# A change to a kernel

A Trainium2 kernel in raw Bass. Each change is traced through the code before it is run; then its result is given, and at the end why.

## The inputs

The reference program's inputs, by name, type and shape:

~~~text
x: float32 [8, 64, 512]
ctx_1024: float32 [8, 1601, 512]
mask_BxS2_bk0: bool [8, 1601]
L0_xattn_kv_gate: float32 []
L0_xattn_gamma_media: float32 [512]
L0_xattn_beta_media: float32 [512]
L0_xattn_gamma_lat: float32 [512]
L0_xattn_beta_lat: float32 [512]
L0_xattn_Wq: float32 [512, 512]
L0_xattn_Wk: float32 [512, 512]
L0_xattn_Wv: float32 [512, 512]
L0_xattn_Wout: float32 [512, 512]
L0_ffn_shared_w1: float32 [2048, 512]
L0_ffn_shared_w2: float32 [512, 2048]
L0_ffn_experts_w1: float32 [8, 2048, 512]
L0_ffn_experts_w2: float32 [8, 512, 2048]
L0_ffn_gate_w: float32 [8, 512]
~~~

## The kernel

This version passes the check below. Parts that the changes do not touch are left out, as marked.

~~~python
from contextlib import ExitStack
import concourse.bass as bass
from concourse import mybir
F32 = mybir.dt.float32
F16 = mybir.dt.float16
U8 = mybir.dt.uint8
U32 = mybir.dt.uint32
I32 = mybir.dt.int32
ALU = mybir.AluOpType
ACT = mybir.ActivationFunctionType
AX = mybir.AxisListType
P = 128
EPS = 1e-5
WEIGHT_SCALE = 256.0
UNSCALE = 1.0 / WEIGHT_SCALE
MASKED = -1e30
LOWEST = -3.0e38
def perceiver_kernel(nc, x, ctx_in, mask, kv_gate, gamma_media, beta_media, gamma_media_cols, gamma_lat, beta_lat,
                     wq, wk_t, wv, wout, w1, w2, gate_w_t, kv_latents, out):
    B, NQ, D = x.shape
    F = ctx_in.shape[1]
    HEADS = 8
    DH = D // HEADS
    DT = D // P
    TOK = B * NQ
    TT = TOK // P
    HQ_TILES = HEADS * NQ // P
    SCALE = float(DH) ** -0.5
    FULL = F // P
    REM = F - FULL * P
    MT = FULL + 1
    KT = MT + 1
    LAT = MT
    KEYS = F + NQ
    CHUNKS = 4
    CH = 416
    LAST = KEYS - (CHUNKS - 1) * CH
    LAST_MEDIA = LAST - NQ
# ... lines 39 to 41 left out
    with es:
        def keep(name, shape, dt):
            return es.enter_context(nc.sbuf_tensor(name, shape, dt))
        def sb(name, shape, dt):
            return first_half.enter_context(nc.sbuf_tensor(name, shape, dt))
        def sem(name):
            return es.enter_context(nc.semaphore(name))
# ... lines 49 to 72 left out
        half = sb("minus_half", [P, MT], F32)
# ... lines 74 to 82 left out
        spare = sb("spare", [P, 1 + HQ_TILES * CHUNKS], F32)
        pool_spare = sb("pool_spare", [P, 1], F32)
        psim = [first_half.enter_context(nc.psum_tensor(f"p_sim{i}", [P, 512], F32)) for i in range(CHUNKS)]
        ptp = [first_half.enter_context(nc.psum_tensor(f"p_tp{i}", [P, 512], F32)) for i in range(2)]
        pum = first_half.enter_context(nc.psum_tensor("p_u_media", [P, 512], F32))
        pul = first_half.enter_context(nc.psum_tensor("p_u_latent", [P, 512], F32))
# ... lines 89 to 115 left out
        AFTER = [{3: [("P", 0, 2)], 7: [("P", 0, 3)]},
# ... lines 117 to 123 left out
        ROUNDS = 24
        PREP = [("x", i) for i in range(14)] + [("q", i) for i in range(4)]
        NPREP = len(PREP)
        def kept(rounds, last):
            return [r for r in rounds if not (last and r[0] in "xq")]
        def cells(t, last, tiles=range(KT)):
            return kept([r for k in tiles for r in AFTER[t].get(k, [])], last)
        def media_bank(t):
            return psim[3] if t == HQ_TILES - 1 else pum
        def rows(k):
            return P if k < FULL else (REM if k == FULL else NQ)
        block = first_half.enter_context(nc.Block())
        @block.sync
        def _(sp):
            sp.dma_start(xres[:], x.rearrange("b n d -> (b n) d").rearrange("(t p) d -> p t d", p=P)).then_inc(s_xin, 16)
            sp.dma_start(wq_f, wq.rearrange("(t p) n -> p t n", p=P)).then_inc(s_wq, 16)
            sp.dma_start(wk_f, wk_t.rearrange("(t p) n -> p t n", p=P)).then_inc(s_wk, 16)
            sp.dma_start(wv_f, wv.rearrange("(t p) n -> p t n", p=P)).then_inc(s_wv, 16)
            sp.wait_ge(s_lat, 2 * TT)
            sp.dma_start(kv_latents.rearrange("(t p) d -> p t d", p=P), kvl).then_inc(s_kvst, 16)
            sp.wait_ge(s_kvst, 16)
            def load_batch(b, first):
                if first:
                    sp.wait_ge(s_whi, 3)
                    sp.wait_ge(s_wlo, 3)
                    sp.wait_ge(s_bk, 1)
                else:
                    sp.wait_ge(s_nh, KT * b)
                    sp.wait_ge(s_nl, KT * b)
                    sp.wait_ge(s_mf, b)
                bs = bass.ds(b, 1) if not isinstance(b, int) else slice(b, b + 1)
                sp.dma_start(xs[:, 0:FULL, :], ctx_in[bs, 0:FULL * P, :].rearrange("o (t p) d -> p (o t) d", p=P)).then_inc(s_ctx, 16)
                sp.dma_start(xs[0:REM, FULL, :], ctx_in[bs, FULL * P:F, :].rearrange("o p d -> (o p) d")).then_inc(s_ctx, 16)
                sp.dma_start(xs[0:NQ, LAT, :], kv_latents.rearrange("(b n) d -> b n d", n=NQ)[bs, :, :].rearrange("o p d -> (o p) d")).then_inc(s_ctx, 16)
                sp.dma_start(mask_u8[:, :], mask[bs, :].broadcast_to((P, F))).then_inc(s_mk, 16)
            load_batch(0, True)
            with sp.Fori(1, B) as b:
                load_batch(b, False)
        @block.gpsimd
        def _(pool):
            pool.dma_start(gl_bc, gamma_lat.broadcast_to((P, D))).then_inc(s_aff, 16)
            pool.dma_start(bl_bc, beta_lat.broadcast_to((P, D))).then_inc(s_aff, 16)
            pool.dma_start(gm_bc[:], gamma_media.broadcast_to((P, D))).then_inc(s_aff, 16)
            pool.dma_start(bm_bc[:], beta_media.broadcast_to((P, D))).then_inc(s_aff, 16)
            pool.dma_start(gm_col[:], gamma_media_cols).then_inc(s_aff, 16)
            pool.dma_start(gate_c[:], kv_gate.broadcast_to((P, 1))).then_inc(s_aff, 16)
            pool.memset(ident[:], 0.0).then_inc(s_id, 1)
            pool.memset(masked[:], MASKED).then_inc(s_half, 1)
            pool.memset(half[:], -0.5).then_inc(s_half, 1)
            pool.wait_ge(s_id, 1)
            pool.affine_select(out=ident[:], in_=ident[:], compare_op=ALU.not_equal, fill=1.0, base=0,
                               pattern=[[-1, P]], channel_multiplier=1).then_inc(s_id, 1)
            pool.wait_ge(s_half, 2)
            for n in range(2):
                pool.wait_ge(s_st, 3 * (n + 1))
                pool.tensor_tensor(rstd[:, 0:TT], mv[:, 0:TT, 1], half[:, 0:TT], ALU.pow).then_inc(s_rs, 1)
            def media_rstd(n):
                pool.wait_ge(s_ve, n)
                pool.tensor_tensor(rstd[:], mv[:, :, 1], half[:], ALU.pow).then_inc(s_rd, 1)
            def mask_bias(b1):
                pool.wait_ge(s_mk, b1 * 16)
                pool.tensor_tensor(pool_spare[:], masked[:], masked[:], ALU.add)
                pool.tensor_copy(mask_f[:], mask_u8[:]).then_inc(s_mc, 1)
                pool.wait_ge(s_mc, b1)
                pool.tensor_tensor(mask_f[:], mask_f[:], masked[:, 0:1].broadcast_to((P, F)), ALU.mult).then_inc(s_mf, 1)
            media_rstd(1)
            mask_bias(1)
            with pool.Fori(1, B) as b:
                media_rstd(b + 1)
                pool.wait_ge(s_sfree, CHUNKS * HQ_TILES * b)
                mask_bias(b + 1)
        @block.scalar
        def _(act):
            def split_hi(out_, in_, scale=1.0):
                return act.activation(out_, in_, ACT.Copy, scale=scale)
# ... lines 199 to 253 left out
            def exponentials(t, b):
                act.wait_ge(s_rm, 4 * (HQ_TILES * b + t) + 4)
                pr = probs[t % 2]
                act.activation(pr[:, 0:F], pr[:, 0:F], ACT.Exp, bias=rmax[:, t % 2, 3:4],
                               accum_out=rsum[:, t % 2, 0:1])
                act.activation(pr[:, F:KEYS], pr[:, F:KEYS], ACT.Exp, bias=rmax[:, t % 2, 2:3],
                               accum_out=rsum[:, t % 2, 1:2]).then_inc(s_exp, 1)
            for r in PREP:
                take(r, 0)
            def row_high(b, first):
                act.wait_ge(s_norm, MT * (b + 1))
                act.wait_ge(s_ctx, 48 * (b + 1))
                if not first:
                    act.wait_ge(s_pv, HQ_TILES * b)
                for k in range(KT):
                    n = NQ if k == LAT else P
                    split_hi(xn[0][0:n, k, :], xs[0:n, k, :]).then_inc(s_nh, 1)
# ... lines 271 to 299 left out
        def _(dve):
            def split_lo(out_, in_, hi, scale=1.0):
                return dve.scalar_tensor_tensor(out_, in_, scale, hi, ALU.mult, ALU.subtract)
# ... lines 303 to 306 left out
            for rep, src in ((0, xres), (1, lat)):
# ... lines 308 to 316 left out
                dve.wait_ge(s_st, 3 * rep + 2)
                dve.tensor_scalar(mv[:, 0:TT, 1], mv[:, 0:TT, 1], EPS, None, ALU.add).then_inc(s_st, 1)
                dve.wait_ge(s_rs, rep + 1)
                for t in range(TT):
# ... lines 321 to 328 left out
            for t in range(TT):
                dve.tensor_tensor(lat[:, t, :], lat[:, t, :], bl_bc, ALU.add).then_inc(s_lat, 1)
            dve.wait_ge(s_lat, TT)
            for t in range(TT):
                dve.tensor_scalar(kvl[:, t, :], lat[:, t, :], gate_c[:, 0:1], None, ALU.mult).then_inc(s_lat, 1)
            for n, (w, f) in enumerate(((wqs, wq_f), (wk, wk_f), (wvs, wv_f))):
                dve.wait_ge(s_whi, n + 1)
# ... lines 336 to 344 left out
            dve.memset(xs[:, FULL:KT, :], 0.0).then_inc(s_bt, 1)
            dve.tensor_tensor(bkh[1][:], bk[:], bkh[0][:], ALU.subtract).then_inc(s_bk, 1)
            for dt in range(DT):
                dve.wait_ge(s_lhi, dt + 1)
# ... lines 349 to 357 left out
            dve.wait_ge(s_qb, 1)
            dve.tensor_scalar(qb_all[:], psim[0][:, 0:B * HQ_TILES], SCALE, None, ALU.mult).then_inc(s_qbs, 1)
            dve.wait_ge(s_qbs, 1)
            def media_stats(b1, tiles):
# ... lines 362 to 373 left out
                dve.wait_ge(s_bs, 2 * b1)
                dve.tensor_scalar(mv[:, :, 1], mv[:, :, 1], EPS, None, ALU.add).then_inc(s_ve, 1)
            def queries(b):
                for h in range(2):
                    last = dve.tensor_copy(qnow[h][:], qbd[h][:, bass.ds(b, 1), :, :].rearrange("p o t q -> p (o t) q"))
                last.then_inc(s_qn, 1)
# ... lines 380 to 421 left out
            def chunk_max(t, c, b):
                dve.wait_ge(s_sim, CHUNKS * (HQ_TILES * b + t) + c + 1)
                dve.tensor_copy(spare[:, 1 + CHUNKS * t + c:2 + CHUNKS * t + c], psim[c][:, 0:1])
                m = LAST_MEDIA if c == CHUNKS - 1 else CH
                lo = c * CH
                ins = dve.tensor_tensor_reduce(probs[t % 2][:, lo:lo + m], psim[c][:, 0:m], mask_f[:, lo:lo + m], SCALE, LOWEST,
                                               ALU.add, ALU.max, cmax[:, t % 2, c:c + 1])
                if c == CHUNKS - 1:
                    ins = dve.tensor_scalar(probs[t % 2][:, F:KEYS], psim[c][:, m:m + NQ], SCALE, LOWEST, ALU.mult, ALU.max,
                                            accum_out=cmax[:, t % 2, 4:5])
                ins.then_inc(s_sfree, 1)
            def row_max(t, b):
                n = 4 * (HQ_TILES * b + t)
                c, m = cmax[:, t % 2, :], rmax[:, t % 2, :]
                dve.wait_ge(s_sfree, CHUNKS * (HQ_TILES * b + t) + CHUNKS)
                dve.tensor_reduce(m[:, 0:1], c[:, 0:4], AX.X, ALU.max).then_inc(s_rm, 1)
                dve.wait_ge(s_rm, n + 1)
                dve.scalar_tensor_tensor(m[:, 1:2], m[:, 0:1], qb_now[:, t:t + 1], c[:, 4:5], ALU.add, ALU.max).then_inc(s_rm, 1)
                dve.wait_ge(s_rm, n + 2)
                dve.tensor_scalar(m[:, 2:3], m[:, 1:2], -1.0, None, ALU.mult).then_inc(s_rm, 1)
                dve.tensor_tensor(m[:, 3:4], qb_now[:, t:t + 1], m[:, 1:2], ALU.subtract).then_inc(s_rm, 1)
            def attended(t, b):
                n = 6 * (HQ_TILES * b + t)
                s = rsum[:, t % 2, :]
                dve.tensor_tensor(unorm[:, 0:1], s[:, 0:1], s[:, 1:2], ALU.add).then_inc(s_u, 1)
                dve.wait_ge(s_u, n + 1)
                dve.reciprocal(unorm[:, 1:2], unorm[:, 0:1]).then_inc(s_u, 1)
# ... lines 449 to 452 left out
                dve.wait_ge(s_u, n + 4)
                dve.scalar_tensor_tensor(usb[:, 1, :], bm_bc[:], unorm[:, 2:3], usb[:, 0, :], ALU.mult, ALU.add).then_inc(s_u, 1)
                dve.wait_ge(s_u, n + 5)
                dve.scalar_tensor_tensor(usb[:, 0, :], pul[:], unorm[:, 1:2], usb[:, 1, :], ALU.mult, ALU.add).then_inc(s_u, 1)
            def row_low(tiles, b):
                for k in tiles:
                    n = NQ if k == LAT else P
                    dve.wait_ge(s_nh, KT * b + k + 1)
                    dve.tensor_tensor(xn[1][0:n, k, :], xs[0:n, k, :], xn[0][0:n, k, :], ALU.subtract).then_inc(s_nl, 1)
            def normalise(tiles, n):
                dve.wait_ge(s_rd, n)
                for k in tiles:
                    dve.tensor_scalar(xs[:, k, :], xs[:, k, :], mv[:, k, 0:1], rstd[:, k:k + 1],
                                      ALU.subtract, ALU.mult).then_inc(s_norm, 1)
            media_stats(1, range(MT))
            queries(0)
# ... lines 469 to 471 left out
            def batch(b, first, last):
                if not first:
                    attended(3, b - 1)
                dve.tensor_copy(qb_now[:], qb_all[:, bass.ds(b * HQ_TILES, HQ_TILES)]).then_inc(s_qbn, 1)
                dve.wait_ge(s_mf, b + 1)
                for c in range(CHUNKS):
# ... lines 478 to 530 left out
            NORMALISED_AFTER = {("P", 2, 2): range(4, 6), ("x", 0): range(6, 8), ("x", 2): range(8, 10), ("P", 2, 3): range(10, 12),
# ... lines 532 to 540 left out
        def _(pe):
            def product(out_, lhs, rhs, first, last):
                pe.matmul(out_, lhs[0], rhs[0], start=first, stop=False)
                pe.matmul(out_, lhs[0], rhs[1], start=False, stop=False)
                return pe.matmul(out_, lhs[1], rhs[0], start=False, stop=last)
# ... lines 546 to 619 left out
            def scores(t, c, b):
                if t > 0:
                    pe.wait_ge(s_sfree, CHUNKS * (HQ_TILES * b + t - 1) + c + 1)
                elif c == CHUNKS - 1 and not (isinstance(b, int) and b == 0):
                    pe.wait_ge(s_u, 6 * HQ_TILES * b - 2)
                n = LAST if c == CHUNKS - 1 else CH
                for dt in range(DT):
                    last = product(psim[c][:, 0:n], [q[:, dt, t * P:(t + 1) * P] for q in qp],
                                   [v[:, dt, c * CH:c * CH + n] for v in xT], dt == 0, dt == DT - 1)
                last.then_inc(s_sim, 1)
            def attend(t, k, b):
                if k == 0:
                    if t == HQ_TILES - 1:
                        pe.wait_ge(s_sfree, CHUNKS * (HQ_TILES * b + t) + CHUNKS)
                    elif not (isinstance(b, int) and b == 0 and t == 0):
                        pe.wait_ge(s_u, 6 * (HQ_TILES * b + t) - 2)
                    if t == 0:
                        pe.wait_ge(s_nl, KT * (b + 1))
                if k == LAT and not (isinstance(b, int) and b == 0 and t == 0):
                    pe.wait_ge(s_u, 6 * (HQ_TILES * b + t))
                if k % 4 == 0:
# ... lines 641 to 652 left out
                def attend_all(t):
                    for k in range(KT):
                        attend(t, k, b)
                        for r in cells(t, last, [k]):
                            n = give(r, b + 1 if r[0] in "xq" else b)
                            if r[0] == "P":
                                p_rounds[r[1]].append(n)
# ... lines 660 to 683 left out
            p_rounds = [[], [], [], []]
            batch(0, True, False)
            with pe.Fori(1, B - 1) as b:
                batch(b, False, False)
            batch(B - 1, False, True)
            give(("U", 3), B - 1)
            give(("V", 3), B - 1)
        first_half.close()
        second_half(nc, es, xres, oT, ident, wout, w1, w2, gate_w_t, out)
def second_half(nc, es, xres, oT, ident, wout, w1, w2, gate_w_t, out):
    TT, D = xres.shape[1], xres.shape[2]
    DT = D // P
    TOK = TT * P
    NQ = P // 2
    NSETS, NJ, _, _, HC = w1.shape
    HT = HC // P
    E = gate_w_t.shape[2]
    assert NSETS == E + 1 and E % 2 == 0 and TOK % P == 0
    def sb(name, shape, dt):
        return es.enter_context(nc.sbuf_tensor(name, shape, dt))
    def sem(name):
        return es.enter_context(nc.semaphore(name))
    CHUNK = 4 * HC
    PARITY = NJ * 2 * 2 * CHUNK
    wbuf = sb("weights_split", [P, 2 * PARITY], F16)
    def split_weights(parity, j, k):
        at = [(((parity * NJ + j) * 2 + k) * 2 + h) * CHUNK for h in range(2)]
        return [wbuf[:, a:a + CHUNK].rearrange("p (t c) -> p t c", t=4) for a in at]
    place = [PARITY]
    def early(words, dt, parts):
        n = words * (2 if dt == F32 else 1)
        a = wbuf[:, place[0]:place[0] + n]
        place[0] += n
        return (a.bitcast(F32) if dt == F32 else a).rearrange("p (t c) -> p t c", t=parts)
    wo_f = early(DT * D, F32, DT)
    wo = [early(DT * D, F16, DT) for _ in range(2)]
    x1 = early(TT * D, F32, TT)
    x2n = early(TT * D, F32, TT)
    x2T = early(TT * D, F32, TT).rearrange("p t (d q) -> p t d q", d=DT)
    x3n = early(TT * D, F32, TT)
    pbd = early(TT * P, F32, TT)
    assert place[0] <= 2 * PARITY
    place[0] = PARITY // 2
    x3T = [early(DT * TOK, F16, DT) for _ in range(2)]
    hT = [[early(HT * TOK, F16, HT) for _ in range(2)] for _ in range(2)]
    hf = early(2 * TOK, F32, 2)
    assert place[0] <= PARITY
    x2 = xres
    x3r = oT
    gw_f = sb("gate_w_f32", [P, DT, E], F32)
    gw = [sb("gate_w_hi", [P, DT, E], F16), sb("gate_w_lo", [P, DT, E], F16)]
    stats = sb("stats2", [P, TT, 6], F32)
    mv = sb("mean_var2", [P, TT, 2], F32)
    rstd = sb("rstd2", [P, TT], F32)
    half = sb("minus_half2", [P, TT], F32)
    smax = sb("self_max", [P, TT], F32)
    ssum = sb("self_sum", [P, TT], F32)
    srec = sb("self_rec", [P, TT], F32)
    iota = sb("iota", [P, TOK], F32)
    ident16 = sb("ident_f16", [P, P], F16)
    before_f = sb("before_f32", [P, P], F32)
    before = sb("before", [P, P], F16)
    ones = sb("ones", [P, P], F16)
    logits = sb("gate_logits", [P, TT, E], F32)
    top = sb("top_values", [P, TT, 8], F32)
    topi = sb("top_index", [P, TT, 8], U32)
    topf = sb("top_index_f", [P, TT, 2], F32)
    gate = sb("gate_step", [P, TT, 4], F32)
    hot = [sb("first_choice", [P, TT, E], F32), sb("second_choice", [P, TT, E], F32)]
    chosen = sb("chosen", [P, TT, E], F32)
    chosen16 = sb("chosen_f16", [P, TT, E], F16)
    gates = sb("gates", [P, TT, E], F32)
    first_gate = sb("first_gate", [P, TT, E], F32)
    gsplit = sb("gates_split", [P, TT, E, 2], F16)
    slot = sb("slot", [P, TT, E], F32)
    rank1 = sb("rank_step", [P, TT, E], F32)
    PAD = 4
    run = sb("block_sums", [1, 4, PAD + E], F32)
    table = sb("counts", [1, E + E + 1], I32)
    wst = [[sb(f"w{k + 1}_f32_{i}", [P, 4, HC], F32) for i in range(2)] for k in range(2)]
    sel = sb("selection", [P, TT, P], F16)
    selT = sb("selection_t", [P, TOK], F16)
    gnow = sb("gates_now", [P, TT, 2], F16)
    gslot = sb("slot_gate", [P, 1], F32)
    xb = [sb("block_x_hi", [P, DT, P], F16), sb("block_x_lo", [P, DT, P], F16)]
    bf = sb("block_hidden_f32", [P, 2, HC], F32)
    bT = [sb("block_hidden_hi", [P, NJ, HC], F16), sb("block_hidden_lo", [P, NJ, HC], F16)]
    yb = [sb("block_y_hi", [P, D], F16), sb("block_y_lo", [P, D], F16)]
    pb = [es.enter_context(nc.psum_tensor(f"p_bank{i}", [P, 512], F32)) for i in range(8)]
    p_y, p_t = pb[6], pb[7]
    p_selT = p_t[:, 0:256].bitcast(F16)
    p_gate = p_t[:, 256:257]
    s_wo, s_gw = sem("wout_loaded"), sem("gate_w_loaded")
    s_woh, s_wol = sem("wout_hi_ready"), sem("wout_lo_ready")
    s_y, s_x1 = sem("out_projected"), sem("x1_ready")
    s_half, s_zero, s_iota = sem("minus_half2_ready"), sem("self_probs_zeroed"), sem("iota_ready")
    s_before, s_const = sem("before_ready"), sem("constants_f16")
    s_st, s_rs, s_n2 = sem("norm_stats"), sem("norm_rstd"), sem("self_norm_ready")
    s_t2, s_c2 = sem("self_transposed"), sem("self_t_ready")
    s_ss, s_mx, s_ex, s_pn = sem("self_scores"), sem("self_max_ready"), sem("self_exp"), sem("self_probs_ready")
    s_so, s_x2, s_n3 = sem("self_out"), sem("x_after_self_ready"), sem("ffn_norm_ready")
    s_t3, s_h3, s_l3 = sem("ffn_transposed"), sem("ffn_t_hi"), sem("ffn_t_lo")
    s_r3h, s_r3l = sem("ffn_rows_hi"), sem("ffn_rows_lo")
    s_lg, s_gt, s_ge = sem("gate_logits_product"), sem("gate_step_done"), sem("gate_exp")
    s_rk, s_rt = sem("ranks_product"), sem("routing_step")
    s_cnt = sem("counts_ready")
    s_wl = [[sem(f"w{k + 1}_loaded{i}") for i in range(2)] for k in range(2)]
    s_wh = [sem(f"w{k + 1}_hi_ready") for k in range(2)]
    s_wlo = [sem(f"w{k + 1}_lo_ready") for k in range(2)]
    s_h, s_hf, s_hh, s_hl = sem("hidden_product"), sem("hidden_ready"), sem("hidden_hi"), sem("hidden_lo")
    s_yp = sem("shared_product")
    s_out = sem("stored")
    s_rc = sem("self_reciprocal")
    s_g1, s_g2, s_g3, s_g4, s_g5 = (sem(f"gate_{n}") for n in ("logits", "top", "index", "weights", "onehot"))
    s_sel, s_gp, s_tr, s_sc = sem("selection_ready"), sem("block_gathered"), sem("selection_transposed"), sem("block_scattered")
    s_xh, s_xl = sem("block_x_hi_ready"), sem("block_x_lo_ready")
    s_stc, s_gs = sem("selection_t_ready"), sem("slot_gate_ready")
    s_bh, s_bf, s_bhh, s_bl = sem("block_hidden_product"), sem("block_hidden_ready"), sem("block_hidden_hi_ready"), sem("block_hidden_lo_ready")
    s_by, s_yh, s_yl = sem("block_product"), sem("block_y_hi_ready"), sem("block_y_lo_ready")
    s_ye = sem("ffn_added")
    def all_blocks(eng, block):
        eng.wait_ge(s_cnt, 1)
        def expert(e, parity, last):
            es_ = slice(e, e + 1) if isinstance(e, int) else bass.ds(e, 1)
            eo_ = slice(E + e, E + e + 1) if isinstance(e, int) else bass.ds(E + e, 1)
            count = eng.value_load(table[0:1, es_], min_val=0, max_val=TOK)
            n0 = eng.value_load(table[0:1, eo_], min_val=0, max_val=2 * TOK // P + E)
            block(e, 0, n0, parity, not last)
            with eng.Fori(1, TOK // P) as k:
                with eng.If(count > k * P):
                    block(e, k, n0 + k, parity, False)
        with eng.Fori(0, E // 2 - 1) as pair:
            expert(pair * 2, 1, False)
            expert(pair * 2 + 1, 0, False)
        expert(E - 2, 1, False)
        expert(E - 1, 0, True)
        return eng.value_load(table[0:1, 2 * E:2 * E + 1], min_val=E, max_val=2 * TOK // P + E)
    block = es.enter_context(nc.Block())
    @block.sync
    def _(sp):
        sp.dma_start(wo_f, wout.rearrange("(t p) n -> p t n", p=P)).then_inc(s_wo, 16)
        sp.dma_start(gw_f[:], gate_w_t).then_inc(s_gw, 16)
        def load(s, j, first):
            sets = slice(s, s + 1) if isinstance(s, int) else bass.ds(s, 1)
            for k, w in enumerate((w1, w2)):
                if not first:
                    sp.wait_ge(s_wh[k], NJ * s + j - 1)
                    sp.wait_ge(s_wlo[k], NJ * s + j - 1)
                sp.dma_start(wst[k][j % 2][:], w[sets, j].rearrange("o p t h -> p (o t) h")).then_inc(s_wl[k][j % 2], 16)
        for j in range(NJ):
            load(0, j, j < 2)
        with sp.Fori(1, NSETS) as s:
            for j in range(NJ):
                load(s, j, False)
        for i in range(TT):
            sp.wait_ge(s_ye, i + 1)
            sp.dma_start(out.rearrange("b n d -> (b n) d")[i * P:(i + 1) * P, :], x2[:, i, :]).then_inc(s_out, 16)
        sp.wait_ge(s_out, 16 * TT)
    @block.gpsimd
    def _(pool):
        pool.memset(half[:], -0.5).then_inc(s_half, 1)
        pool.memset(before_f[:], 1.0).then_inc(s_half, 1)
        pool.iota(iota[:], [[1, TOK]], base=0, channel_multiplier=0, allow_small_or_imprecise_dtypes=True).then_inc(s_iota, 1)
        pool.wait_ge(s_half, 2)
        pool.affine_select(out=before_f[:], in_=before_f[:], compare_op=ALU.is_gt, fill=0.0, base=0,
                           pattern=[[1, P]], channel_multiplier=-1).then_inc(s_before, 1)
        for n in range(2):
            pool.wait_ge(s_st, 3 * (n + 1))
            pool.tensor_tensor(rstd[:], mv[:, :, 1], half[:], ALU.pow).then_inc(s_rs, 1)
    @block.scalar
    def _(act):
        def copy(out_, in_, scale=1.0):
            return act.activation(out_, in_, ACT.Copy, scale=scale)
        def high(s, j, k, parity, chunk, free=None):
            act.wait_ge(s_wl[k][j % 2], 16 * (NJ // 2 * s + j // 2 + 1))
            if free is not None:
                act.wait_ge(*free)
            copy(split_weights(parity, chunk, k)[0], wst[k][j % 2][:], WEIGHT_SCALE).then_inc(s_wh[k], 1)
        act.wait_ge(s_wo, 16)
        copy(wo[0], wo_f, WEIGHT_SCALE).then_inc(s_woh, 1)
        act.wait_ge(s_gw, 16)
        copy(gw[0][:], gw_f[:], WEIGHT_SCALE).then_inc(s_woh, 1)
        high(0, 0, 0, 0, 0)
        high(0, 0, 1, 0, 0)
        for i in range(TT):
            act.wait_ge(s_t2, i + 1)
            copy(x2T[:, i, :, :], pb[4 + i][:].rearrange("p (t q) -> p t q", q=P)).then_inc(s_c2, 1)
        act.wait_ge(s_zero, 1)
        for i in range(TT):
            act.wait_ge(s_mx, i + 1)
            for b in range(2):
                r = slice(NQ * b, NQ * b + NQ)
                last = act.activation(pbd[r, i, r], pb[i][r, r], ACT.Exp, bias=smax[r, i:i + 1], accum_out=ssum[r, i:i + 1])
            last.then_inc(s_ex, 1)
        high(0, 1, 0, 0, 1)
        high(0, 1, 1, 0, 1)
        for i in range(TT):
            act.wait_ge(s_t3, i + 1)
            copy(x3T[0][:, :, i * P:(i + 1) * P], pb[i][:].rearrange("p (t q) -> p t q", q=P)).then_inc(s_h3, 1)
        def hidden(j):
            for ht in range(HT):
                n = HT * j + ht
                act.wait_ge(s_h, n + 1)
                if n >= 2:
                    act.wait_ge(s_hl, n - 1)
                act.activation(hf[:, ht % 2, :], pb[4 + ht % 2][:], ACT.Silu, scale=UNSCALE).then_inc(s_hf, 1)
# ... lines 890 to 907 left out
        def y_high(n):
            act.wait_ge(s_by, n + 1)
            act.wait_ge(s_gs, n + 1)
            copy(yb[0][:], p_y[:], gslot[:, 0:1]).then_inc(s_yh, 1)
        def block_(e, k, n, parity, prefetch):
            def next_weights(*pieces):
                if prefetch:
                    for piece in pieces:
                        high(e + 2, piece // 2, piece % 2, 1 - parity, piece // 2)
            def silu(j):
                act.wait_ge(s_bh, n * NJ + (j + 1))
                if j >= 2:
                    act.wait_ge(s_bl, n * NJ + (j - 1))
                act.activation(bf[:, j % 2, :], pb[4 + j % 2][:], ACT.Silu, scale=UNSCALE).then_inc(s_bf, 1)
                act.wait_ge(s_bf, n * NJ + (j + 1))
                copy(bT[0][:, j, :], bf[:, j % 2, :]).then_inc(s_bhh, 1)
            y_high(n)
            act.wait_ge(s_gp, n * 2 + 1)
            copy(xb[0][:], pb[4][:].rearrange("p (t q) -> p t q", q=P)).then_inc(s_xh, 1)
            next_weights(0)
            act.wait_ge(s_gs, n + 2)
            act.wait_ge(s_sc, n + 1)
            copy(selT[:], p_selT).then_inc(s_stc, 1)
            silu(0)
            next_weights(1, 2)
            silu(1)
            next_weights(3, 4)
            silu(2)
            next_weights(5)
            silu(3)
            next_weights(6, 7)
        total = all_blocks(act, block_)
        y_high(total)
    @block.vector
    def _(dve):
        def low(s, j, k, parity, chunk):
            hi, lo = split_weights(parity, chunk, k)
            dve.wait_ge(s_wh[k], NJ * s + j + 1)
            for t in range(4):
                last = dve.scalar_tensor_tensor(lo[:, t, :], wst[k][j % 2][:, t, :], WEIGHT_SCALE, hi[:, t, :], ALU.mult, ALU.subtract)
            last.then_inc(s_wlo[k], 1)
        dve.memset(pbd, 0.0).then_inc(s_zero, 1)
        dve.wait_ge(s_woh, 1)
        for t in range(DT):
            last = dve.scalar_tensor_tensor(wo[1][:, t, :], wo_f[:, t, :], WEIGHT_SCALE, wo[0][:, t, :], ALU.mult, ALU.subtract)
        last.then_inc(s_wol, 1)
        dve.wait_ge(s_woh, 2)
        dve.scalar_tensor_tensor(gw[1][:], gw_f[:], WEIGHT_SCALE, gw[0][:], ALU.mult, ALU.subtract).then_inc(s_wol, 1)
        dve.memset(ones[:], 1.0)
        dve.tensor_copy(ident16[:], ident[:])
        dve.memset(gslot[:], 0.0).then_inc(s_gs, 1)
        dve.memset(selT[:], 0.0)
        dve.memset(run[:], 0.0)
        dve.memset(table[:], 0)
        dve.wait_ge(s_before, 1)
        dve.tensor_copy(before[:], before_f[:]).then_inc(s_const, 1)
        for i in range(TT):
            dve.wait_ge(s_y, i + 1)
            dve.scalar_tensor_tensor(x1[:, i, :], pb[i][:], UNSCALE, xres[:, i, :], ALU.mult, ALU.add).then_inc(s_x1, 1)
        def layernorm(src, dst, ready, n, done):
            for i in range(TT):
# ... lines 969 to 975 left out
            dve.wait_ge(s_st, 3 * n + 2)
            dve.tensor_scalar(mv[:, :, 1], mv[:, :, 1], EPS, None, ALU.add).then_inc(s_st, 1)
            if n == 0:
                low(0, 0, 0, 0, 0)
            dve.wait_ge(s_rs, n + 1)
            for i in range(TT):
                dve.tensor_scalar(dst[:, i, :], src[:, i, :], mv[:, i, 0:1], rstd[:, i:i + 1],
                                  ALU.subtract, ALU.mult).then_inc(done, 1)
        layernorm(x1, x2n, s_x1, 0, s_n2)
        low(0, 0, 1, 0, 0)
        for i in range(TT):
            dve.wait_ge(s_ss, i + 1)
            for b in range(2):
                r = slice(NQ * b, NQ * b + NQ)
                last = dve.tensor_reduce(smax[r, i:i + 1], pb[i][r, r], AX.X, ALU.max, negate=True)
            last.then_inc(s_mx, 1)
        for i in range(TT):
            dve.wait_ge(s_ex, i + 1)
            dve.reciprocal(srec[:, i:i + 1], ssum[:, i:i + 1]).then_inc(s_rc, 1)
        for i in range(TT):
            dve.wait_ge(s_rc, i + 1)
            dve.tensor_scalar(pbd[:, i, :], pbd[:, i, :], srec[:, i:i + 1], None, ALU.mult).then_inc(s_pn, 1)
        for i in range(TT):
            dve.wait_ge(s_so, i + 1)
            dve.tensor_tensor(x2[:, i, :], pb[4 + i][:], x1[:, i, :], ALU.add).then_inc(s_x2, 1)
        layernorm(x2, x3n, s_x2, 1, s_n3)
        low(0, 1, 0, 0, 1)
        for i in range(TT):
            c = slice(i * P, (i + 1) * P)
            dve.wait_ge(s_h3, i + 1)
            dve.tensor_tensor(x3T[1][:, :, c], pb[i][:].rearrange("p (t q) -> p t q", q=P), x3T[0][:, :, c], ALU.subtract).then_inc(s_l3, 1)
        def hidden(j):
            for ht in range(HT):
                n = HT * j + ht
                dve.wait_ge(s_hf, n + 1)
                if j >= 2:
                    dve.wait_ge(s_yp, TT * (j - 1))
                dve.tensor_copy(hT[j % 2][0][:, ht, :], hf[:, ht % 2, :]).then_inc(s_hh, 1)
                dve.wait_ge(s_hh, n + 1)
                dve.tensor_tensor(hT[j % 2][1][:, ht, :], hf[:, ht % 2, :], hT[j % 2][0][:, ht, :], ALU.subtract).then_inc(s_hl, 1)
        dve.wait_ge(s_lg, 1)
        dve.tensor_scalar(logits[:], p_y[:, 0:TT * E].rearrange("p (t e) -> p t e", e=E), UNSCALE, None, ALU.mult).then_inc(s_g1, 1)
        hidden(0)
        low(0, 1, 1, 0, 1)
        for i in range(TT):
            dve.wait_ge(s_g1, 1)
            dve.max(top[:, i, :], logits[:, i, :]).then_inc(s_g2, 1)
        for i in range(TT):
            dve.wait_ge(s_g2, i + 1)
            dve.max_index(topi[:, i, :], top[:, i, :], logits[:, i, :]).then_inc(s_g3, 1)
            dve.tensor_tensor(gate[:, i, 0:1], top[:, i, 1:2], top[:, i, 0:1], ALU.subtract).then_inc(s_gt, 1)
        dve.wait_ge(s_g3, TT)
        dve.tensor_copy(topf[:], topi[:, :, 0:2]).then_inc(s_g4, 1)
        dve.wait_ge(s_iota, 1)
        dve.wait_ge(s_g4, 1)
        for i in range(TT):
            for c in range(2):
                last = dve.tensor_scalar(hot[c][:, i, :], iota[:, 0:E], topf[:, i, c:c + 1], None, ALU.is_equal)
        last.then_inc(s_rt, 1)
        dve.wait_ge(s_rt, 1)
        dve.tensor_tensor(chosen[:], hot[0][:], hot[1][:], ALU.add).then_inc(s_rt, 1)
        dve.wait_ge(s_rt, 2)
        dve.tensor_copy(chosen16[:], chosen[:]).then_inc(s_rt, 1)
        hidden(1)
        for i in range(TT):
            dve.wait_ge(s_r3h, i + 1)
            dve.tensor_tensor(x3r[1][:, i, :], x3n[:, i, :], x3r[0][:, i, :], ALU.subtract).then_inc(s_r3l, 1)
        dve.wait_ge(s_ge, 1)
        dve.tensor_scalar(gate[:, :, 2], gate[:, :, 1], 1.0, None, ALU.add).then_inc(s_g4, 1)
        dve.wait_ge(s_g4, 2)
        dve.reciprocal(gate[:, :, 3], gate[:, :, 2]).then_inc(s_g4, 1)
# ... lines 1047 to 1049 left out
        for i in range(TT):
            last = dve.tensor_scalar(first_gate[:, i, :], hot[0][:, i, :], gate[:, i, 3:4], None, ALU.mult)
        last.then_inc(s_g5, 1)
        dve.wait_ge(s_g5, 1)
        for i in range(TT):
            last = dve.scalar_tensor_tensor(gates[:, i, :], hot[1][:, i, :], gate[:, i, 2:3], first_gate[:, i, :], ALU.mult, ALU.add)
        last.then_inc(s_g5, 1)
        dve.wait_ge(s_g5, 2)
        dve.tensor_copy(gsplit[:, :, :, 0], gates[:]).then_inc(s_g5, 1)
        dve.wait_ge(s_g5, 3)
        dve.tensor_tensor(gsplit[:, :, :, 1], gates[:], gsplit[:, :, :, 0], ALU.subtract).then_inc(s_g5, 1)
        dve.wait_ge(s_rk, 1)
        dve.scalar_tensor_tensor(rank1[:], p_t[:, 0:TT * E].rearrange("p (t e) -> p t e", e=E), 1.0, chosen[:], ALU.add, ALU.mult).then_inc(s_rt, 1)
        dve.wait_ge(s_rt, 4)
        dve.tensor_scalar(slot[:], rank1[:], -1.0, None, ALU.add).then_inc(s_rt, 1)
        counts = p_t[0:1, TT * E:(TT + 1) * E]
        dve.tensor_copy(table[0:1, 0:E], counts)
        dve.tensor_scalar(run[:, 3, PAD:], counts, P + 0.5, 1.0, ALU.is_gt, ALU.add).then_inc(s_rt, 1)
        for i, k in enumerate((2, 3)):
            dve.wait_ge(s_rt, 6 + i)
            dst = run[:, 2 if k == 2 else 0, PAD:]
            dve.scalar_tensor_tensor(dst, counts, k * P + 0.5, run[:, 3 if k == 2 else 2, PAD:], ALU.is_gt, ALU.add).then_inc(s_rt, 1)
        for i in range(3):
            a, b = i % 2, (i + 1) % 2
            dve.wait_ge(s_rt, 8 + i)
            dve.tensor_tensor(run[:, b, PAD:], run[:, a, PAD:], run[:, a, PAD - (1 << i):PAD + E - (1 << i)], ALU.add).then_inc(s_rt, 1)
        dve.wait_ge(s_rt, 11)
        dve.tensor_copy(table[0:1, E + 1:], run[:, 1, PAD:]).then_inc(s_cnt, 1)
        low(0, 2, 0, 0, 0)
        low(0, 2, 1, 0, 0)
        hidden(2)
        low(0, 3, 0, 0, 1)
        low(0, 3, 1, 0, 1)
        low(1, 0, 0, 1, 0)
        low(1, 0, 1, 1, 0)
        hidden(3)
        for j in range(1, NJ):
            low(1, j, 0, 1, j)
            low(1, j, 1, 1, j)
        def y_low(n):
            dve.wait_ge(s_yh, n + 1)
            dve.scalar_tensor_tensor(yb[1][:], p_y[:], gslot[:, 0:1], yb[0][:], ALU.mult, ALU.subtract).then_inc(s_yl, 1)
        def block_(e, k, n, parity, prefetch):
            def next_weights(*pieces):
                if prefetch:
                    for piece in pieces:
                        low(e + 2, piece // 2, piece % 2, 1 - parity, piece // 2)
            def hidden_low(j):
                dve.wait_ge(s_bhh, n * NJ + (j + 1))
                dve.tensor_tensor(bT[1][:, j, :], bf[:, j % 2, :], bT[0][:, j, :], ALU.subtract).then_inc(s_bl, 1)
            experts = slice(e, e + 1) if isinstance(e, int) else bass.ds(e, 1)
            slots = slice(0, P) if isinstance(k, int) else bass.ds(k * P, P)
            dve.tensor_copy(gnow[:], gsplit[:, :, experts, :].rearrange("p t o h -> p t (o h)"))
            dve.tensor_tensor(sel[:], iota[:, slots].rearrange("p (o c) -> p o c", o=1).broadcast_to((P, TT, P)),
                              slot[:, :, experts].broadcast_to((P, TT, P)), ALU.is_equal).then_inc(s_sel, 1)
            y_low(n)
            dve.wait_ge(s_xh, n + 1)
            dve.wait_ge(s_gp, n * 2 + 2)
            dve.tensor_copy(xb[1][:], pb[5][:].rearrange("p (t q) -> p t q", q=P)).then_inc(s_xl, 1)
            dve.wait_ge(s_tr, n + 1)
            dve.wait_ge(s_yl, n + 1)
            dve.tensor_copy(gslot[:], p_gate).then_inc(s_gs, 1)
            next_weights(0)
            hidden_low(0)
            next_weights(1, 2)
            hidden_low(1)
            next_weights(3, 4)
            hidden_low(2)
            next_weights(5)
            hidden_low(3)
            next_weights(6, 7)
        total = all_blocks(dve, block_)
        y_low(total)
        for i in range(TT):
            dve.wait_ge(s_yp, NJ * TT + i + 1)
            dve.scalar_tensor_tensor(x2[:, i, :], pb[i][:], UNSCALE, x2[:, i, :], ALU.mult, ALU.add).then_inc(s_ye, 1)
    @block.tensor
    def _(pe):
        def product(out_, lhs, rhs, first, last):
            pe.matmul(out_, lhs[0], rhs[0], start=first, stop=False)
            pe.matmul(out_, lhs[0], rhs[1], start=False, stop=False)
            return pe.matmul(out_, lhs[1], rhs[0], start=False, stop=last)
        pe.wait_ge(s_wol, 1)
        for i in range(TT):
            for t in range(DT):
                last = product(pb[i][:], [o[:, t, i * P:(i + 1) * P] for o in oT], [w[:, t, :] for w in wo], t == 0, t == DT - 1)
            last.then_inc(s_y, 1)
        for i in range(TT):
            pe.wait_ge(s_n2, i + 1)
            for dt in range(DT):
# ... lines 1140 to 1147 left out
        for i in range(TT):
            pe.wait_ge(s_pn, i + 1)
            pe.matmul(pb[4 + i][:], pbd[:, i, :], x2n[:, i, :], start=True, stop=True).then_inc(s_so, 1)
        for i in range(TT):
            pe.wait_ge(s_n3, i + 1)
# ... lines 1153 to 1156 left out
        for i in range(TT):
            pe.wait_ge(s_l3, i + 1)
            for dt in range(DT):
                last = product(p_y[:, i * E:(i + 1) * E], [v[:, dt, i * P:(i + 1) * P] for v in x3T], [g[:, dt, :] for g in gw], dt == 0, dt == DT - 1)
        last.then_inc(s_lg, 1)
        def hidden(j):
            pe.wait_ge(s_wlo[0], j + 1)
            for ht in range(HT):
                n = HT * j + ht
                if n >= 2:
                    pe.wait_ge(s_hf, n - 1)
                w = split_weights(0, j % 2, 0)
                for dt in range(DT):
                    last = product(pb[4 + ht % 2][:], [v[:, dt, ht * P:(ht + 1) * P] for v in w], [v[:, dt, :] for v in x3T], dt == 0, dt == DT - 1)
                last.then_inc(s_h, 1)
        def output(j):
            pe.wait_ge(s_wlo[1], j + 1)
            pe.wait_ge(s_hl, HT * j + HT)
            w = split_weights(0, j % 2, 1)
            for i in range(TT):
                for ht in range(HT):
                    last = product(pb[i][:], [h[:, ht, i * P:(i + 1) * P] for h in hT[j % 2]], [v[:, ht, :] for v in w],
                                   j == 0 and ht == 0, False)
                last.then_inc(s_yp, 1)
        hidden(0)
        hidden(1)
        output(0)
        pe.wait_ge(s_const, 1)
        pe.wait_ge(s_rt, 3)
        for i in range(TT):
            for t in range(i):
                pe.matmul(p_t[:, i * E:(i + 1) * E], ones[:], chosen16[:, t, :], start=t == 0, stop=False)
            pe.matmul(p_t[:, i * E:(i + 1) * E], before[:], chosen16[:, i, :], start=i == 0, stop=True)
        for t in range(TT):
            last = pe.matmul(p_t[:, TT * E:(TT + 1) * E], ones[:], chosen16[:, t, :], start=t == 0, stop=t == TT - 1)
        last.then_inc(s_rk, 1)
        pe.wait_ge(s_g1, 1)
        pe.matmul(p_y[:], selT[:, 0:P], selT[:], start=True, stop=True).then_inc(s_by, 1)
        for j in range(2, NJ):
            hidden(j)
            output(j - 1)
        output(NJ - 1)
        def scatter(n, final):
            pe.wait_ge(s_yl, n + 1)
            for i in range(TT):
                for h in range(2):
                    last = pe.matmul(pb[i][:], selT[:, i * P:(i + 1) * P], yb[h][:], start=False, stop=final and h == 1)
                if final:
                    last.then_inc(s_yp, 1)
            if not final:
                last.then_inc(s_sc, 1)
        def block_(e, k, n, parity, prefetch):
            def b_hidden(j):
                if isinstance(k, int):
                    pe.wait_ge(s_wlo[0], (e + 1) * NJ + (j + 1))
                if j >= 2:
                    pe.wait_ge(s_bf, n * NJ + (j - 1))
                w = split_weights(parity, j, 0)
                for ht in range(HT):
                    for dt in range(DT):
                        last = product(pb[4 + j % 2][:, ht * P:(ht + 1) * P], [v[:, dt, ht * P:(ht + 1) * P] for v in w],
                                       [v[:, dt, :] for v in xb], dt == 0, dt == DT - 1)
                last.then_inc(s_bh, 1)
            def b_output(j):
                if isinstance(k, int):
                    pe.wait_ge(s_wlo[1], (e + 1) * NJ + (j + 1))
                pe.wait_ge(s_bl, n * NJ + (j + 1))
                w = split_weights(parity, j, 1)
                for ht in range(HT):
                    last = product(p_y[:], [v[:, j, ht * P:(ht + 1) * P] for v in bT], [v[:, ht, :] for v in w],
                                   j == 0 and ht == 0, j == NJ - 1 and ht == HT - 1)
                if j == NJ - 1:
                    last.then_inc(s_by, 1)
            pe.wait_ge(s_sel, n + 1)
            for h in range(2):
                for dt in range(DT):
                    for i in range(TT):
                        last = pe.matmul(pb[4 + h][:, dt * P:(dt + 1) * P], x3r[h][:, i, dt * P:(dt + 1) * P], sel[:, i, :],
                                         start=i == 0, stop=i == TT - 1)
                last.then_inc(s_gp, 1)
            for i in range(TT):
                pe.transpose(p_selT[:, i * P:(i + 1) * P], sel[:, i, :], ident16[:])
            for i in range(TT):
                for h in range(2):
                    last = pe.matmul(p_gate, sel[:, i, :], gnow[:, i, h:h + 1], start=i == 0 and h == 0, stop=i == TT - 1 and h == 1)
            last.then_inc(s_tr, 1)
            scatter(n, False)
            pe.wait_ge(s_xl, n + 1)
            b_hidden(0)
            for j in range(1, NJ):
                b_hidden(j)
                b_output(j - 1)
            b_output(NJ - 1)
        total = all_blocks(pe, block_)
        scatter(total, True)
def kernel(x, ctx_1024, mask_BxS2_bk0, L0_xattn_kv_gate, L0_xattn_gamma_media, L0_xattn_beta_media, L0_xattn_gamma_lat,
           L0_xattn_beta_lat, L0_xattn_Wq, L0_xattn_Wk, L0_xattn_Wv, L0_xattn_Wout, L0_ffn_shared_w1, L0_ffn_shared_w2,
# ... lines 1254 to 1259 left out
    def given(name, a):
        arrays[name] = np.ascontiguousarray(a)
        return nc.dram_tensor(name, arrays[name].shape, mybir.dt.from_np(arrays[name].dtype), kind="ExternalInput").ap()
    D = x.shape[2]
    DT = D // P
    HC = 512
    w1 = np.concatenate([np.asarray(L0_ffn_shared_w1)[None], np.asarray(L0_ffn_experts_w1)])
    w2 = np.concatenate([np.asarray(L0_ffn_shared_w2)[None], np.asarray(L0_ffn_experts_w2)])
    sets, hidden, _ = w1.shape
    w1 = w1.reshape(sets, hidden // HC, HC, DT, P).transpose(0, 1, 4, 3, 2)
# ... lines 1270 to 1272 left out
    out = nc.dram_tensor("out", tuple(x.shape), F32, kind="ExternalOutput").ap()
    perceiver_kernel(
# ... lines 1275 to 1291 left out
        kv_latents=nc.dram_tensor("kv_latents", (x.shape[0] * x.shape[1], D), F32, kind="Internal").ap(),
# ... lines 1293 to 1297 left out
~~~

## The check

Each version is built for the chip and then run in the instruction-level simulator with its race detector on. The run must end, and the outputs must be finite and agree with the reference within bounds. A version can fail by a data race, a semaphore race, a deadlock, NaN or inf, wrong values, a read of memory that it has not written, or a refusal by the build. The simulator fills memory that was never written with NaN and refuses most reads of bytes that still belong to an earlier tile. The race detector takes semaphore waits and drains, with what follows from them, as order. Queue order serves between TensorE's matmuls and transposes, except in the row-tile case below; on another engine it does not order a compute instruction's write after an earlier compute instruction's read, whatever the distance. It also counts as data races, when nothing orders them, two engines on one PSUM bank and 32-partition quadrant, reads included; two matmuls from different row tiles of one tiling mode into one bank and quadrant; and two Pool instructions in which different Q7 cores both read or both write the same 16 partitions, the cores being counted from each operand's start partition. A wait on an engine's compute instruction covers its earlier compute instructions. Most reads of SBUF or PSUM bytes last written under another tensor's name are refused, padding included.

## Change 1, to the kernel above

~~~diff
--- before.py
+++ after.py
@@ -739,7 +739,9 @@
     smax = sb("self_max", [P, TT], F32)
     ssum = sb("self_sum", [P, TT], F32)
     srec = sb("self_rec", [P, TT], F32)
-    iota = sb("iota", [P, TOK], F32)
+    iota = sb("iota", [P, P], F32)
+    block_start = sb("block_start", [P, TT], F32)
+    slot_now = sb("slot_now", [P, TT], F32)
     ident16 = sb("ident_f16", [P, P], F16)
     before_f = sb("before_f32", [P, P], F32)
     before = sb("before", [P, P], F16)
@@ -764,6 +766,7 @@
     sel = sb("selection", [P, TT, P], F16)
     selT = sb("selection_t", [P, TOK], F16)
     gnow = sb("gates_now", [P, TT, 2], F16)
+    spare = sb("pool_spare2", [P, 1], F32)
     gslot = sb("slot_gate", [P, 1], F32)
     xb = [sb("block_x_hi", [P, DT, P], F16), sb("block_x_lo", [P, DT, P], F16)]
     bf = sb("block_hidden_f32", [P, 2, HC], F32)
@@ -796,6 +799,7 @@
     s_rc = sem("self_reciprocal")
     s_g1, s_g2, s_g3, s_g4, s_g5 = (sem(f"gate_{n}") for n in ("logits", "top", "index", "weights", "onehot"))
     s_sel, s_gp, s_tr, s_sc = sem("selection_ready"), sem("block_gathered"), sem("selection_transposed"), sem("block_scattered")
+    s_sn = sem("slot_now_ready")
     s_xh, s_xl = sem("block_x_hi_ready"), sem("block_x_lo_ready")
     s_stc, s_gs = sem("selection_t_ready"), sem("slot_gate_ready")
     s_bh, s_bf, s_bhh, s_bl = sem("block_hidden_product"), sem("block_hidden_ready"), sem("block_hidden_hi_ready"), sem("block_hidden_lo_ready")
@@ -843,13 +847,29 @@
     def _(pool):
         pool.memset(half[:], -0.5).then_inc(s_half, 1)
         pool.memset(before_f[:], 1.0).then_inc(s_half, 1)
-        pool.iota(iota[:], [[1, TOK]], base=0, channel_multiplier=0, allow_small_or_imprecise_dtypes=True).then_inc(s_iota, 1)
+        pool.iota(iota[:], [[1, P]], base=0, channel_multiplier=0, allow_small_or_imprecise_dtypes=True).then_inc(s_iota, 1)
+        pool.iota(block_start[:], [[P, TT]], base=0, channel_multiplier=0, allow_small_or_imprecise_dtypes=True).then_inc(s_iota, 1)
         pool.wait_ge(s_half, 2)
         pool.affine_select(out=before_f[:], in_=before_f[:], compare_op=ALU.is_gt, fill=0.0, base=0,
                            pattern=[[1, P]], channel_multiplier=-1).then_inc(s_before, 1)
         for n in range(2):
             pool.wait_ge(s_st, 3 * (n + 1))
             pool.tensor_tensor(rstd[:], mv[:, :, 1], half[:], ALU.pow).then_inc(s_rs, 1)
+        def block_(e, k, n, parity, prefetch):
+            experts = slice(e, e + 1) if isinstance(e, int) else bass.ds(e, 1)
+            ks = slice(k, k + 1) if isinstance(k, int) else bass.ds(k, 1)
+            pool.wait_ge(s_tr, n + 1)
+            pool.tensor_tensor(spare[:], half[:, 0:1], half[:, 0:1], ALU.add)
+            pool.tensor_tensor(slot_now[:], slot[:, :, experts].rearrange("p t o -> p (t o)"),
+                               block_start[:, ks].broadcast_to((P, TT)), ALU.subtract).then_inc(s_sn, 1)
+            pool.wait_ge(s_sn, n + 1)
+            pool.tensor_tensor(spare[:], half[:, 0:1], half[:, 0:1], ALU.add)
+            pool.tensor_copy(gnow[:], gsplit[:, :, experts, :].rearrange("p t o h -> p t (o h)"))
+            for i in range(TT):
+                last = pool.tensor_scalar(sel[:, i, :], iota[:, 0:P], slot_now[:, i:i + 1], None, ALU.is_equal)
+            last.then_inc(s_sel, 1)
+        pool.wait_ge(s_iota, 2)
+        all_blocks(pool, block_)
     @block.scalar
     def _(act):
         def copy(out_, in_, scale=1.0):
@@ -1097,16 +1117,11 @@
             def hidden_low(j):
                 dve.wait_ge(s_bhh, n * NJ + (j + 1))
                 dve.tensor_tensor(bT[1][:, j, :], bf[:, j % 2, :], bT[0][:, j, :], ALU.subtract).then_inc(s_bl, 1)
-            experts = slice(e, e + 1) if isinstance(e, int) else bass.ds(e, 1)
-            slots = slice(0, P) if isinstance(k, int) else bass.ds(k * P, P)
-            dve.tensor_copy(gnow[:], gsplit[:, :, experts, :].rearrange("p t o h -> p t (o h)"))
-            dve.tensor_tensor(sel[:], iota[:, slots].rearrange("p (o c) -> p o c", o=1).broadcast_to((P, TT, P)),
-                              slot[:, :, experts].broadcast_to((P, TT, P)), ALU.is_equal).then_inc(s_sel, 1)
             y_low(n)
             dve.wait_ge(s_xh, n + 1)
             dve.wait_ge(s_gp, n * 2 + 2)
             dve.tensor_copy(xb[1][:], pb[5][:].rearrange("p (t q) -> p t q", q=P)).then_inc(s_xl, 1)
-            dve.wait_ge(s_tr, n + 1)
+            dve.wait_ge(s_tr, n + 2)
             dve.wait_ge(s_yl, n + 1)
             dve.tensor_copy(gslot[:], p_gate).then_inc(s_gs, 1)
             next_weights(0)
@@ -1190,11 +1205,13 @@
         for t in range(TT):
             last = pe.matmul(p_t[:, TT * E:(TT + 1) * E], ones[:], chosen16[:, t, :], start=t == 0, stop=t == TT - 1)
         last.then_inc(s_rk, 1)
-        pe.wait_ge(s_g1, 1)
-        pe.matmul(p_y[:], selT[:, 0:P], selT[:], start=True, stop=True).then_inc(s_by, 1)
         for j in range(2, NJ):
             hidden(j)
             output(j - 1)
+        pe.wait_ge(s_g1, 1)
+        pe.matmul(p_y[:], selT[:, 0:P], selT[:], start=True, stop=True).then_inc(s_by, 1)
+        pe.wait_ge(s_cnt, 1)
+        pe.matmul(p_gate, selT[:, 0:P], selT[:, 0:1], start=True, stop=True).then_inc(s_tr, 1)
         output(NJ - 1)
         def scatter(n, final):
             pe.wait_ge(s_yl, n + 1)
~~~

### Trace

1. Hunks in order.
- `iota` shrinks from [P, TOK] to [P, P]. New F32 tensors are `block_start` and `slot_now` [P, TT].
- New F32 `spare`, named "pool_spare2", [P, 1].
- New semaphore `s_sn`.
- Pool: two iotas raise `s_iota`. A new `block_` writes `spare`, `slot_now`, `gnow` and `sel`, and raises `s_sn` and `s_sel`. It waits on `s_tr` and `s_sn`; before its blocks Pool waits on `s_iota` and `s_cnt`.
- DVE: the `gnow` and `sel` writes are removed, and the `s_tr` threshold moves from n + 1 to n + 2.
- PE: the dummy `p_y` matmul moves after the `j in range(2, NJ)` loop. A new wait on `s_cnt` and a dummy matmul into `p_gate` (bank 7) raise `s_tr`.

2. Are the selection values the same? Before, `iota` 0..511 was sliced at k*P and compared with `slot`. Now `slot_now = slot - block_start[k]`, with `block_start` = 0, 128, 256, 384 for TT = 4, compared with 0..127. For slot 130: k=0 gives 130, no match; k=1 gives 2, a match at column 2. An unchosen row has `rank1` = 0 and slot -1, so the difference is -1 or lower and never matches. These are small integers, exact in fp32. The values agree.

3. Who else reads `iota`? DVE reads `iota[:, 0:E]` for `hot`, after `dve.wait_ge(s_iota, 1)`. E columns lie inside P. The semaphore now reaches 2. Could the `block_start` increment satisfy that wait first? Both come from the Pool queue. Each Q7 core takes the next instruction only after its own share of this one, so the first iota completes on all cores before the second can. The 1 belongs to `iota`. Pool waits for 2 before its blocks, which covers both tensors.

4. Are the Pool operands legal? All are in SBUF, so the PSUM ban is not met. `slot[:, :, experts]` merges a size-1 dim into t; the stride stays E. The stride-0 broadcast in `in1` has the form already used for `masked`. `slot_now[:, i:i + 1]` is a [P, 1] pointer scalar. Every operand starts at partition 0, so each core stays on its own 16 partitions. Space falls: 1536 bytes leave and 36 arrive per partition.

5. Are Pool's inputs from DVE ordered? `all_blocks` begins with `eng.wait_ge(s_cnt, 1)`. The increment is on the last `table` copy, after `slot` (`s_rt` 5) and both halves of `gsplit` in DVE's stream, so the wait covers them. `half` was waited through `s_half` 2.

6. `s_tr` counting. The dummy makes it 1, and block n makes it n + 2. Pool block 0 waits 1, block 1 waits 2 (block 0's gate matmuls done), and block n waits n + 1. PE's reads of `sel` (gather, transpose, gate) and of `gnow` for block n - 1 all precede that increment, and matmuls complete in program order. Overwriting `sel` and `gnow` is safe. DVE needs block n's own gate, n + 2, which is what its line now says. Block 0 waits 2, so the dummy cannot release it.

7. Same-engine hazards on Pool. `slot_now` is read by `tensor_scalar` after `pool.wait_ge(s_sn, n + 1)`, so its write has completed. Is rewriting it in block n ordered after block n - 1's reads? `s_tr` = n + 1 comes from PE after `pe.wait_ge(s_sel, n)`, and that is raised by the last `tensor_scalar`, covering the earlier three. The two `spare` writes are separated by the `s_sn` wait, and across blocks by the same PE chain. PE's `s_sel` wait also covers the earlier `gnow` copy. The block numbers stay contiguous because every expert runs k = 0 and then its conditional blocks, the same on Pool as elsewhere.

8. Removing `s_sel` from DVE drops an order PE used to inherit. What did it protect at block 0?
- Banks 4 and 5 were last read by ACT in `hidden(3)`. `output(3)` waits `s_hl` = HT*3 + HT, whose DVE instruction follows `s_hf`. This is closed.
- `x3r[1]` is written by DVE before `s_cnt`, and PE now waits `s_cnt`. `x3r[0]` is covered through DVE's `s_r3h` wait.
- Bank 7 held ranks and counts. Every DVE read of `p_t` precedes `s_cnt`, so the dummy and the later transposes follow them.

9. What did it protect at a middle block, n to n + 1? Bank 7: ACT reads `p_selT` and DVE reads `p_gate` of block n, and PE's next transposes and gate matmuls overwrite them. In block n, `b_output(NJ - 1)` waits `s_bl` = n*NJ + NJ. That DVE instruction follows the `gslot` copy and waits on `s_bhh`, which ACT raises after the `selT` copy. Both reads are ordered before PE goes on. The same chain covers banks 4 and 5 (the `silu` reads and DVE's `pb[5]` copy). ACT against DVE on bank 7 stays ordered by `s_gs` n + 2.

10. Does prefetch lose an order? ACT in block 0 overwrites parity 0 weights only after `s_gp` 1, issued by PE after `output(3)`. DVE's `low` waits on `s_wh`. This order does not rest on the removed DVE increment of `s_sel`. For later blocks, `y_high(n)` waits `s_by` n + 1, after the last `b_output`. It holds.

11. The moved `p_y` dummy. Its logits reader is done at `s_g1`. The printed waiter on `s_by` is `y_high`; ACT lines 890 to 907 are left out and not guessed at. Then ACT and DVE read bank 6, and PE rewrites it in `b_output(0)` after `scatter` waited `s_yl` 1. This is ordered. `selT` was zeroed by DVE before `s_g1`, so both dummies read written bytes, and ACT overwrites `selT` only after `s_sc`.

12. Can anything cycle? PE reaches `wait_ge(s_cnt, 1)` after `output(2)`, which already needed `s_hl` from DVE's `hidden(2)`, issued after the `s_cnt` instruction. So the wait is already met. Then the dummy gives `s_tr` 1, Pool gives `s_sel` 1, PE gathers and gives `s_tr` 2, and DVE, having passed `y_low(0)` through ACT and `s_by` 1, copies `gslot`. At the last block Pool's wait is on the previous block only, and `scatter(total)` depends on `s_by`, `s_yh` and `s_yl`. No cycle appears.

13. Weighing. No fault was found. The riskiest new access is PE's overwrite of bank 7 in block n + 1, now released by Pool rather than DVE. It is closed by `pe.wait_ge(s_bl, n * NJ + (j + 1))` at j = NJ - 1. Next is Pool's overwrite of `sel`, closed by `pool.wait_ge(s_tr, n + 1)`. The remaining doubt is builder acceptance of the register-indexed Pool operands, and the left-out ACT lines. The forecast is a pass.

Verdict before the run: it passes the check (chance of passing: 88 in 100).

### Result

The version passed the check.

## Why change 1 passed

A near version failed with a data race:

~~~text
RaceCondition: Single-core race (core 0)
WRITE(slot_now) without proper synchronization with prior op READ(slot_now) which is Pool instruction #60, but this WRITE is only synchronized with Pool instructions through #57.
Prior Instruction I-4625 :  PL TensorScalarPtr out=[dt.float16@selection_set:[[512, 128], [1, 128]]] in=[dt.float32@iota_set:[[128, 128], [1, 128]], dt.float32@slot_now_set:[[4, 128], [1, 1]]] op0=AluOpType.is_equal reverse0=False op1=AluOpType.bypass reverse1=False apply_transpose=False is_tensor_scalar_addr=False is_scalar_tensor_tensor=False is_tensor_tensor_scan=False negate_second_output=False 
[cut]
~~~

From that version to this one:

~~~diff
--- before.py
+++ after.py
@@ -859,7 +859,8 @@
             experts = slice(e, e + 1) if isinstance(e, int) else bass.ds(e, 1)
             ks = slice(k, k + 1) if isinstance(k, int) else bass.ds(k, 1)
+            pool.wait_ge(s_tr, n + 1)
+            pool.tensor_tensor(spare[:], half[:, 0:1], half[:, 0:1], ALU.add)
             pool.tensor_tensor(slot_now[:], slot[:, :, experts].rearrange("p t o -> p (t o)"),
                                block_start[:, ks].broadcast_to((P, TT)), ALU.subtract).then_inc(s_sn, 1)
-            pool.wait_ge(s_tr, n + 1)
             pool.wait_ge(s_sn, n + 1)
             pool.tensor_tensor(spare[:], half[:, 0:1], half[:, 0:1], ALU.add)
~~~

The easiest place to break is Pool's rewrite of `slot_now` in block n, because the four `is_equal` instructions of block n - 1 read it as their scalar. `pool.wait_ge(s_tr, n + 1)` now stands before the subtraction. The dummy gate matmul supplies one increment, so n + 1 means that PE finished block n - 1's gate matmuls. PE got there after `pe.wait_ge(s_sel, n)`, which the last `is_equal` raises, and a wait on an engine's compute instruction covers that engine's earlier compute instructions.

The near version placed the subtraction before that wait. Its newest Pool order was then the previous block's `s_sn` wait. The message names exactly this pair: a write of `slot_now` against a `TensorScalarPtr` reading it, Pool instruction #60, with order only through #57. By count, #57 is likely the previous subtraction, followed by the `spare` write, the `gnow` copy and the first `is_equal` at #60.

The deciding rule is the check's: queue order on Pool does not order a write after an earlier read. The GPSIMD page says that a core begins the next instruction after its own share of the last. All these operands start at partition 0, so the page gives no clear harm from the near version on a chip, where the message reports a race. Not run on a chip.

The trace in hindsight. The forecast was right. Step 7 decided it: it follows `s_tr` = n + 1 back through `pe.wait_ge(s_sel, n)` to the last `tensor_scalar`, which closes the `slot_now` rewrite. Step 6 supplies the count, 1 from the dummy and n + 2 after block n. Step 11 left ACT's unprinted lines open, and step 13 left open whether the builder accepts the register-indexed Pool operands; the pass settles both for the build and the simulator only.

To carry over. When per-block work moves to Pool with a scratch tensor rewritten each block, check that the wait proving the last block's readers finished stands before the first write of that scratch, and not only before the writes that other engines read.
